# A change to a kernel

A Trainium2 kernel in raw Bass. Each change is traced through the code before it is run; then its result is given, and at the end why.

## The inputs

The reference program's inputs, by name, type and shape:

~~~text
x: float32 [8, 256, 256]
ctx_1024: float32 [8, 256, 256]
mask_BxS2_bk0: bool [8, 256]
mask_BxS2_ff1: float32 [8, 256]
g_xattn: float32 [2]
g_ffn: float32 [2]
L0_xattn_ln_x_w: float32 [256]
L0_xattn_ln_x_b: float32 [256]
L0_xattn_ln_l_w: float32 [256]
L0_xattn_ln_l_b: float32 [256]
L0_xattn_Wq: float32 [256, 512]
L0_xattn_Wkv: float32 [256, 1024]
L0_xattn_q_scale: float32 [64]
L0_xattn_k_scale: float32 [64]
L0_xattn_Wo: float32 [512, 256]
L0_xattn_ln_o_w: float32 [256]
L0_xattn_ln_o_b: float32 [256]
L0_ffn_Wq: float32 [256, 1024]
L0_ffn_bq: float32 [1024]
L0_ffn_Wk: float32 [256, 1024]
L0_ffn_bk: float32 [1024]
L0_ffn_Wv: float32 [256, 1024]
L0_ffn_bv: float32 [1024]
L0_ffn_Wr: float32 [256, 16]
L0_ffn_br: float32 [16]
L0_ffn_Wo: float32 [256, 256]
L0_ffn_bo: float32 [256]
L1_xattn_wq: float32 [256, 256]
L1_xattn_wk: float32 [256, 256]
L1_xattn_wv: float32 [256, 256]
L1_xattn_ln_gamma: float32 [256]
L1_xattn_ln_beta: float32 [256]
L1_xattn_dense_w: float32 [256, 256]
L1_xattn_dense_b: float32 [256]
L1_ffn_gate_w: float32 [256, 8]
L1_ffn_experts: float32 [8, 256, 256]
~~~

## The kernel

This version passes the check below. Parts that the changes do not touch are left out, as marked.

~~~python
from contextlib import ExitStack
import concourse.bass as bass
from concourse import mybir
F32 = mybir.dt.float32
F16 = mybir.dt.float16
I32 = mybir.dt.int32
U32 = mybir.dt.uint32
U8 = mybir.dt.uint8
ALU = mybir.AluOpType
ACT = mybir.ActivationFunctionType
AX = mybir.AxisListType.X
P = 128
B, S, D = 8, 256, 256
NT = S // P
ND = D // P
HA, DH = 8, 64
INNER = HA * DH
KV = 2 * S
KT = KV // P
UNITS = HA * NT
OFF = 1e30
NH_B, NA_B = 16, 4
ROW_B = 7 * DH + 2
BIAS_B = 11 * DH
HC, DC = 16, 16
HP_C = P // DC
E, M = 8, 32
SINKHORN = 8
class Chain:
    def __init__(self, eng, sem):
        self.eng, self.sem, self.base, self.n = eng, sem, 0, 0
    def step(self, ins):
        self.n += 1
        return ins.then_inc(self.sem, 1)
    def wait(self):
        if isinstance(self.base, int) and self.base + self.n <= 0:
            return
        self.eng.wait_ge(self.sem, self.base + self.n)
    def mark(self):
        self.per, self.n = self.n, 0
        return self.per
    def leave(self, base):
        self.base, self.n = 0, base
def need(eng, sem, value):
    if isinstance(value, int) and value <= 0:
        return
    eng.wait_ge(sem, value)
def build(nc, io, stages=4):
    with ExitStack() as ctx:
        def sb(name, shape, dt=F32):
            return ctx.enter_context(nc.sbuf_tensor(name, shape, dt))
        def sem(name):
            return ctx.enter_context(nc.semaphore(name))
        pe_, dve_, act_, pool_ = nc.tensor, nc.vector, nc.scalar, nc.gpsimd
        banks = [ctx.enter_context(nc.psum_tensor(f"bank{i}", [P, 512], F32)) for i in range(8)]
        def bank16(i):
            return banks[i][:, :].bitcast(F16)
        def heads(ap):
            return ap.rearrange("p (h d) -> p h d", d=DH)
        def across(ap, n):
            return ap.unsqueeze(2).broadcast_to([P, ap.shape[1], n])
# ... lines 62 to 80 left out
        ident = sb("ident", [P, P])
# ... lines 82 to 84 left out
        mask8 = sb("mask8", [P, B, S], U8)
        gates = sb("gates", [P, 4])
        wq_a = carve([P, ND, INNER], F32, h_flat, taken_h)
        wkv_a = carve([P, ND, 2 * INNER])
        wo_a = carve([P, INNER // P, D], F32, h_flat, taken_h)
# ... lines 90 to 96 left out
        xn_a = carve([P, KT, D])
        xT_a = carve([P, ND, KV])
# ... lines 99 to 107 left out
        mask_row = sb("mask_row", [P, KV])
# ... lines 109 to 114 left out
        o_a = carve([P, INNER], F32, h_flat, taken_h)
        oT_a = carve([P, INNER // P, P], F32, h_flat, taken_h)
        stat_o = sb("stat_o", [P, 6])
        mv_o = sb("mv_o", [P, 2])
        rstd_o = sb("rstd_o", [P, 2])
        y_a = carve([P, D], F32, h_flat, taken_h)
# ... lines 121 to 206 left out
        x_in = [sem(f"x_in{i}") for i in range(4)]
        c_in = [sem(f"c_in{i}") for i in range(4)]
        w_in = sem("w_in"); w2_in = sem("w2_in"); small_in = sem("small_in")
# ... lines 210 to 217 left out
        a_pT = [sem("a_pT_dve"), sem("a_pT_act")]; a_pv = sem("a_pv")
        a_on = sem("a_on"); a_oT_ps = sem("a_oT_ps"); a_oT = sem("a_oT"); a_wo_ps = sem("a_wo_ps")
# ... lines 220 to 292 left out
            def rstd(b):
                need(pool, c_var, b + 1)
                ch.step(pool_.tensor_tensor(rstd_c[:, 1, :], mv_c[:, :, 1], eps6[:, 0:6], ALU.add))
                ch.wait()
                ch.step(pool_.tensor_tensor(rstd_c[:, 0, :], rstd_c[:, 1, :], half[:, 0:6], ALU.pow))
                ch.wait()
                ch.step(pool_.tensor_tensor(rstd_c[:, 1, :], rstd_c[:, 0, :], mv_c[:, :, 0], ALU.mult))
                ch.wait()
                pool_.tensor_tensor(rstd_c[:, 1, :], rstd_c[:, 1, :], minus1[:, 0:6], ALU.mult).then_inc(c_rstd, 1)
# ... lines 302 to 306 left out
            def out_rstd(b):
                need(pool, c_yvar, b + 1)
                ch.step(pool_.tensor_tensor(rstd_y[:, 0, :], mv_y[:, :, 1], eps6[:, 0:NT], ALU.add))
                ch.wait()
                pool_.tensor_tensor(rstd_y[:, 1, :], rstd_y[:, 0, :], half[:, 0:NT], ALU.pow).then_inc(c_yrstd, 1)
            def residual(b):
                need(pool, c_yg, b + 1)
                ch.step(pool_.tensor_tensor(y_c[:, :, :], y_c[:, :, :],
                                            gated_rows[:, 1:2, :].broadcast_to([P, NT, D]), ALU.add))
                ch.wait()
                pool.sem_inc(held_pool, 1)
                xt = x_all[:, bass.ds(NT * b, NT), :]
                pool_.tensor_tensor(xt, xt, y_c[:, :, :], ALU.add).then_inc(c_x, 1)
# ... lines 320 to 342 left out
        def dve_late(dve, ch):
            def hold(semaphore, value):
                dve.wait_ge(semaphore, value)
                if not isinstance(value, int):
                    dve.sem_inc(held, 1)
# ... lines 348 to 383 left out
                def low(j):
                    need(dve, b_hi, NA_B * b + j + 1)
                    w, bank = head_w[:, par, j, :], banks[j % 2]
                    dve_.scalar_tensor_tensor(q_low[:, j, :], bank[:, 0:S], w[:, BIAS_B:BIAS_B + 1], q_high[:, j, :],
                                              ALU.add, ALU.subtract)
                    kl = k_both[DH:P, j, :]
                    dve_.scalar_tensor_tensor(kl, bank[DH:P, S:2 * S], w[DH:P, BIAS_B + 1:BIAS_B + 2], kl,
                                              ALU.add, ALU.subtract).then_inc(b_lo, 1)
                def maximum(j):
                    need(dve, b_s_ps, NA_B * b + j + 1)
                    dve_.tensor_reduce(negmax_b[:, j, :], banks[2 + j % 2][:, :].rearrange("p (t n) -> p t n", n=S),
                                       AX, ALU.max, negate=True).then_inc(b_max, 1)
                def copy_pT(j):
                    need(dve, b_pT_ps, NA_B * b + j + 1)
                    need(dve, b_pv, NA_B * b + j - 1)
                    dve_.tensor_copy(probsT[:, j % 2, :], banks[4 + j % 2][:, :]).then_inc(b_pT[0], 1)
# ... lines 400 to 437 left out
            def stats(b):
                need(dve, c_q_ps, b + 1)
                for t in range(NT):
                    ch.step(dve_.bn_stats(stat_c[:, t, :], banks[1][:, D * t:D * t + D]))
                need(dve, c_kv_ps, b + 1)
                for t in range(NT):
                    for w in range(2):
                        ch.step(dve_.bn_stats(stat_c[:, 2 + 2 * t + w, :], banks[2 + t][:, D * w:D * w + D]))
                hold(dve_steps, ch.base + ch.n)
                if not isinstance(b, int) or b:
                    hold(c_kvn, b)
                for i in range(6):
                    last = dve_.bn_aggr(mv_c[:, i, :], stat_c[:, i, :])
                last.then_inc(c_var, 1)
# ... lines 452 to 463 left out
            def own_queries(b):
                need(dve, c_relu, b + 1)
                dve_.tensor_scalar(qpT_c[:, :, :], qpT_c[:, :, :], 1e-6, None, ALU.add).then_inc(c_qp, 1)
                need(dve, c_qp, b + 1)
                need(dve, c_num_ps, b)
# ... lines 469 to 484 left out
            def own_sums(b):
# ... lines 486 to 495 left out
                last.then_inc(c_kvm, 1)
            def divide(b):
                need(dve, c_num_ps, b + 1)
                for dt in range(ND):
                    num = banks[6 + dt][:, 0:DC * (DC + 1)].rearrange("p (n e) -> p n e", e=DC + 1)
                    ch.step(dve_.tensor_scalar(den_c[:, dt, :], num[:, :, DC], 1e-6, None, ALU.add))
                ch.wait()
                ch.step(dve_.reciprocal(den_c[:, :, :], den_c[:, :, :]))
                ch.wait()
                need(dve, c_aT_ps, b)
                for dt in range(ND):
                    num = banks[6 + dt][:, 0:DC * (DC + 1)].rearrange("p (n e) -> p n e", e=DC + 1)
                    last = dve_.tensor_tensor(att_c[:, dt, :].rearrange("p (n e) -> p n e", e=DC), num[:, :, 0:DC],
                                              across(den_c[:, dt, :], DC), ALU.mult)
                last.then_inc(c_att, 1)
            def out_stats(b):
                need(dve, c_y_ps, b + 1)
                need(dve, c_x, b)
                ch.step(dve_.tensor_tensor(y_c[:, :, :], banks[5][:, :].rearrange("p (t n) -> p t n", n=D),
                                           norm_rows[:, 2:3, :].broadcast_to([P, NT, D]), ALU.add))
                ch.wait()
                for t in range(NT):
                    ch.step(dve_.bn_stats(stat_y[:, t, :], y_c[:, t, :]))
                hold(dve_steps, ch.base + ch.n)
                for t in range(NT):
                    last = dve_.bn_aggr(mv_y[:, t, :], stat_y[:, t, :])
                last.then_inc(c_yvar, 1)
            def out_norm(b):
                need(dve, c_yrstd, b + 1)
                for t in range(NT):
                    ch.step(dve_.tensor_scalar(y_c[:, t, :], y_c[:, t, :], mv_y[:, t, 0:1], rstd_y[:, 1, t:t + 1],
                                               ALU.subtract, ALU.mult))
                ch.wait()
                dve_.tensor_tensor(y_c[:, :, :], y_c[:, :, :], gated_rows[:, 0:1, :].broadcast_to([P, NT, D]),
                                   ALU.mult).then_inc(c_yg, 1)
            def turn(i, first=True, second=True, third=True):
                if second:
                    norm_q(i + 1)
# ... lines 534 to 630 left out
            for b in range(B):
                dve.wait_ge(e_o_ps, b + 1)
                xt = x_all[:, NT * b:NT * b + NT, :]
                dve_.scalar_tensor_tensor(xt, banks[2 + b % 2][:, :].rearrange("p (t n) -> p t n", n=D), gates[:, 3:4],
                                          xt, ALU.mult, ALU.add).then_inc(e_x, 1)
        def act_late(act):
            def copy_hT(n, sums):
# ... lines 638 to 644 left out
            def attend(b, par):
                def high(j):
                    need(act, b_qk_ps, NA_B * b + j + 1)
                    w, bank = head_w[:, par, j, :], banks[j % 2]
                    act_.activation(q_high[:, j, :], bank[:, 0:S], ACT.Identity, bias=w[:, BIAS_B:BIAS_B + 1])
                    act_.activation(k_both[:, j, :], bank[:, S:2 * S], ACT.Identity,
                                    bias=w[:, BIAS_B + 1:BIAS_B + 2]).then_inc(b_hi, 1)
                def exps(j):
                    need(act, b_max, NA_B * b + j + 1)
                    need(act, b_pT_ps, NA_B * b + j - 1)
                    for t in range(NT):
                        last = act_.activation(probs[:, j % 2, S * t:S * t + S], banks[2 + j % 2][:, S * t:S * t + S],
                                               ACT.Exp, bias=negmax_b[:, j, t:t + 1], scale=1.0,
                                               accum_out=rowsum_b[:, t, j:j + 1])
                    last.then_inc(b_ex, 1)
                def copy_pT(j):
                    need(act, b_pT_ps, NA_B * b + j + 1)
                    need(act, b_pv, NA_B * b + j - 1)
                    act_.activation(probsT[:, j % 2, :], banks[4 + j % 2][:, :], ACT.Copy).then_inc(b_pT[1], 1)
                high(0)
                high(1)
# ... lines 666 to 687 left out
            def copy_ctxT(b):
                need(act, c_cT_ps, b + 1)
                act_.activation(ctxT[:, :, :], banks[0][:, :].rearrange("p (k n) -> p k n", n=S), ACT.Copy)\
                    .then_inc(c_cT, 1)
# ... lines 692 to 713 left out
            def copy_attT(b):
                need(act, c_aT_ps, b + 1)
                act_.activation(attT_c[:, :, :], banks[5][:, :].rearrange("p (k n) -> p k n", n=S), ACT.Copy)\
                    .then_inc(c_aT, 1)
            def turn(i, first=True, second=True, third=True):
                if second:
                    norm_kv(i + 1)
# ... lines 721 to 737 left out
            for b in range(B):
                act.wait_ge(e_xg_ps, b + 1)
                act_.activation(xgT[:, :, :, b, :], banks[b % 2][:, :].rearrange("p (a e m) -> p a e m", a=ND, m=M),
                                ACT.Copy).then_inc(e_xg, 1)
            for e in range(1, E, 2):
                act.wait_ge(e_yT_ps, e + 1)
                act_.activation(yT[:, :, :, e, :], banks[4 + e % 4][:, :].rearrange("p (a b m) -> p a b m", a=ND, m=M),
                                ACT.Copy).then_inc(e_yT[1], 1)
            for b in range(B):
                act.wait_ge(e_y_ps, b + 1)
# ... lines 748 to 754 left out
        def pe_late(pe):
# ... lines 756 to 786 left out
                def scores_of(j):
                    need(pe, b_lo, NA_B * b + j + 1)
                    need(pe, b_ex, NA_B * b + j - 1)
                    for t in range(NT):
                        for v, q in enumerate((q_high, q_low)):
                            last = pe_.matmul(banks[2 + j % 2][:, S * t:S * t + S], q[:, j, P * t:P * t + P],
                                              k_both[:, j, :], start=v == 0, stop=v == 1)
                    last.then_inc(b_s_ps, 1)
                def transposes_p(j):
                    need(pe, b_ex, NA_B * b + j + 1)
                    need(pe, b_pT[j % 2], NA_B // 2 * b + j // 2)
                    for t in range(NT):
                        for k in range(NT):
                            last = pe_.transpose(banks[4 + j % 2][:, S * k + P * t:S * k + P * t + P],
                                                 probs[:, j % 2, S * t + P * k:S * t + P * k + P], ident[:, :])
                    last.then_inc(b_pT_ps, 1)
                def values(j):
                    need(pe, b_pT[j % 2], NA_B // 2 * b + j // 2 + 1)
                    if j == 0:
                        need(pe, b_v, b + 1)
                        need(pe, b_x, b)
                    for t in range(NT):
                        for k in range(NT):
                            at = D * t + DH * j
                            last = pe_.matmul(banks[7][:, at:at + DH],
                                              probsT[:, j % 2, S * k + P * t:S * k + P * t + P],
                                              v_b[:, k, DH * j:DH * j + DH], start=k == 0, stop=k == NT - 1)
                    last.then_inc(b_pv, 1)
# ... lines 815 to 860 left out
            def project(b, par):
                need(pe, c_cur, b + 1)
                for k in range(ND):
                    for t in range(NT):
                        last = pe_.transpose(banks[0][:, S * k + P * t:S * k + P * t + P],
                                             ctx_b[:, par, t, P * k:P * k + P], ident[:, :])
                last.then_inc(c_cT_ps, 1)
                for t in range(NT):
                    for k in range(ND):
                        last = pe_.matmul(banks[1][:, D * t:D * t + D], hT[:, par, k, P * t:P * t + P],
                                          w_c[:, 0, k, :], start=k == 0, stop=k == ND - 1)
                last.then_inc(c_q_ps, 1)
                need(pe, c_cT, b + 1)
                need(pe, c_kvn, b)
                for t in range(NT):
                    for k in range(ND):
                        last = pe_.matmul(banks[2 + t][:, :], ctxT[:, k, P * t:P * t + P], w_c[:, 1:3, k, :],
                                          start=k == 0, stop=k == ND - 1)
                last.then_inc(c_kv_ps, 1)
# ... lines 880 to 905 left out
            def transposes_att(b):
# ... lines 907 to 911 left out
                last.then_inc(c_aT_ps, 1)
            def out_project(b):
                need(pe, c_aT, b + 1)
                for t in range(NT):
                    for k in range(ND):
                        last = pe_.matmul(banks[5][:, D * t:D * t + D], attT_c[:, k, P * t:P * t + P],
                                          dense_c[:, k, :], start=k == 0, stop=k == ND - 1)
                last.then_inc(c_y_ps, 1)
            def turn(i, par, first=True, second=True, third=True):
                if third:
                    numerators(i)
# ... lines 923 to 1016 left out
        tok = "b (t p) d -> p (b t) d"
        rows = "(t p) n -> p t n"
        @block.sync
        def _(sp):
            x_v, c_v = io["x"].rearrange(tok, p=P), io["ctx_1024"].rearrange(tok, p=P)
            for i in range(4):
                sp.dma_start(c_all[:, 4 * i:4 * i + 4, :], c_v[:, 4 * i:4 * i + 4, :]).then_inc(c_in[i], 16)
                sp.dma_start(x_all[:, 4 * i:4 * i + 4, :], x_v[:, 4 * i:4 * i + 4, :]).then_inc(x_in[i], 16)
                if i == 0:
                    sp.dma_start(wkv_a[:, :, :], io["L0_xattn_Wkv"].rearrange(rows, p=P)).then_inc(w_in, 16)
                    sp.dma_start(wq_a[:, :, :], io["L0_xattn_Wq"].rearrange(rows, p=P)).then_inc(w_in, 16)
                if i == 1:
                    sp.dma_start(wo_a[:, :, :], io["L0_xattn_Wo"].rearrange(rows, p=P)).then_inc(w2_in, 16)
            sp.dma_start(head_tab[:, :, 0:6 * DH], io["head_weights"]).then_inc(b_in, 16)
            sp.dma_start(head_tab[:, :, 6 * DH:7 * DH],
                         io["L0_ffn_bv"].rearrange("(h d) -> h d", d=DH).unsqueeze(0).broadcast_to([P, NH_B, DH]))\
                .then_inc(b_in, 16)
            sp.dma_start(head_tab[:, :, 7 * DH:ROW_B], io["head_biases"]).then_inc(b_in, 16)
            sp.dma_start(w_router[:, :, :], io["L0_ffn_Wr"].rearrange(rows, p=P)).then_inc(b_in, 16)
            sp.dma_start(b_router[:, :], io["L0_ffn_br"].unsqueeze(0).broadcast_to([B, NH_B])).then_inc(b_in, 16)
            sp.dma_start(wo_b[:, :, :], io["L0_ffn_Wo"].rearrange(rows, p=P)).then_inc(b_in, 16)
            sp.dma_start(bo_b[:, :], io["L0_ffn_bo"].unsqueeze(0).broadcast_to([P, D])).then_inc(b_in, 16)
            for i, w in enumerate(("wq", "wk", "wv")):
                sp.dma_start(w_c[:, i, :, :], io[f"L1_xattn_{w}"].rearrange(rows, p=P)).then_inc(c_w_in, 16)
            sp.dma_start(dense_c[:, :, :], io["L1_xattn_dense_w"].rearrange(rows, p=P)).then_inc(c_w_in, 16)
            for i, w in enumerate(("ln_gamma", "ln_beta", "dense_b")):
                sp.dma_start(norm_rows[:, i, :], io[f"L1_xattn_{w}"].unsqueeze(0).broadcast_to([P, D]))\
                    .then_inc(c_w_in, 16)
            sp.dma_start(norm_cols[:, :, :], io["norm_cols"]).then_inc(c_w_in, 16)
            sp.dma_start(em[:, :], io["em"]).then_inc(c_w_in, 16)
            sp.dma_start(w_gate[:, :, :], io["L1_ffn_gate_w"].rearrange(rows, p=P)).then_inc(e_in, 16)
            sp.wait_ge(r_chosen, 1)
            sp.dma_start(chosen[0:1, :], chosen8[:, :]).then_inc(r_sent, 16)
            if stages > 3:
                sp.wait_ge(b_sel, B)
                sp.dma_start(w_exp[:, :, :, :], io["L1_ffn_experts"].rearrange("e (t p) n -> p e t n", p=P))\
                    .then_inc(e_in, 16)
            out_v = io["out"].rearrange(tok, p=P)
            if stages < 4:
                sp.wait_ge(*{1: (a_x, NT * B), 2: (b_x, B), 3: (c_x, B)}[stages])
                sp.dma_start(out_v, x_all[:, :, :]).then_inc(out_done, 16)
                sp.wait_ge(out_done, 16)
            else:
                for b in range(B):
                    sp.wait_ge(e_x, b + 1)
                    sp.dma_start(out_v[:, NT * b:NT * b + NT, :], x_all[:, NT * b:NT * b + NT, :]).then_inc(out_done, 16)
                sp.wait_ge(out_done, 16 * B)
        @block.gpsimd
        def _(pool):
# ... lines 1066 to 1093 left out
            ch.wait()
            pool_.tensor_copy(ident16[:, :], ident[:, :]).then_inc(ident_ready, 1)
            pool.wait_ge(small_in, SMALL * 16)
            pool.wait_ge(gates_ready, 1)
            ch.step(pool_.tensor_scalar(ln_o[:, :, :], ln_o[:, :, :], gates[:, 0:1], 1.0, ALU.mult, ALU.mult))
            start = ch.n
            def rstd(b):
                need(pool, a_var, b + 1)
                need(pool, a_xn, b)
                ch.step(pool_.tensor_tensor(tiny_a[:, 0, :], mv_a[:, :, 1], eps5[:, 0:KT], ALU.add))
                ch.wait()
                ch.step(pool_.tensor_tensor(rstd_a[:, :], tiny_a[:, 0, :], half[:, 0:KT], ALU.pow))
                ch.wait()
                lat, t = rstd_a[:, NT:KT], tiny_a[:, 1, NT:KT]
                ch.step(pool_.tensor_tensor(t, lat, lat, ALU.mult))
                ch.wait()
                ch.step(pool_.tensor_tensor(t, t, mv_a[:, NT:KT, 1], ALU.mult))
                ch.wait()
                ch.step(pool_.tensor_tensor(t, t, eps5[:, 0:NT], ALU.add))
                ch.wait()
                ch.step(pool_.tensor_tensor(t, t, half[:, 0:NT], ALU.pow))
                ch.wait()
                pool_.tensor_tensor(lat, lat, t, ALU.mult).then_inc(a_rstd, 1)
            def norms(b, i):
                need(pool, a_ss, 6 * b + i + 1)
                pool_.tensor_tensor(rnorm[:, i, :], sumsq[:, i, :], half[:, 0:HA], ALU.pow).then_inc(a_rn, 1)
            def low(b, i):
                need(pool, a_hi, 6 * b + i + 1)
                dst = kk16[:, i, :, :] if i < KT else qq16[:, i - KT, :, :]
                pool_.tensor_tensor(dst[:, :, DH:2 * DH], heads(normed[:, i % 2, :]), dst[:, :, 0:DH],
                                    ALU.subtract).then_inc(a_lo, 1)
            def out_rstd(b, qt):
                need(pool, a_ovar, NT * b + qt + 1)
                ch.step(pool_.tensor_tensor(rstd_o[:, 0:1], mv_o[:, 1:2], eps5[:, 0:1], ALU.add))
                ch.wait()
                pool_.tensor_tensor(rstd_o[:, 1:2], rstd_o[:, 0:1], half[:, 0:1], ALU.pow).then_inc(a_orstd, 1)
            def residual(b, qt):
                need(pool, a_y, NT * b + qt + 1)
                ch.step(pool_.tensor_tensor(y_a[:, :], y_a[:, :], ln_o[:, 0, :], ALU.mult))
                ch.wait()
                ch.step(pool_.tensor_tensor(y_a[:, :], y_a[:, :], ln_o[:, 1, :], ALU.add))
                ch.wait()
                pool.sem_inc(held_pool, 1)
                xt = x_all[:, NT * b + qt, :]
                pool_.tensor_tensor(xt, xt, y_a[:, :], ALU.add).then_inc(a_x, 1)
            def batch(b):
                rstd(b)
                for i in range(KT + NT + 1):
                    if i < KT + NT:
                        norms(b, i)
                    if i:
                        low(b, i - 1)
                for qt in range(NT):
                    out_rstd(b, qt)
                    residual(b, qt)
            ch.n = start
            batch(0)
            per = ch.n - start
            with pool.Fori(1, B) as b:
                ch.base, ch.n = start + per * b, 0
                batch(b)
            ch.leave(start + per * B)
            if stages > 1:
                pool_late(pool, ch)
        @block.vector
        def _(dve):
            ch = Chain(dve, dve_steps)
            ch.step(dve_.memset(mask_row[:, :], 0.0))
            dve.wait_ge(small_in, SMALL * 16)
            ch.step(dve_.tensor_tensor(qk_scale[:, 0, :], qk_scale[:, 0, :], qk_scale[:, 1, :], ALU.mult))
            start = ch.n
            def hold(semaphore, value):
                if isinstance(value, int) and value <= 0:
                    return
                dve.wait_ge(semaphore, value)
                if not isinstance(value, int):
                    dve.sem_inc(held, 1)
            def token_tile(b, t):
                return c_all[:, NT * b + t, :] if t < NT else x_all[:, NT * b + t - NT, :]
            def stats(b):
                for t in range(KT):
                    ch.step(dve_.bn_stats(stat_a[:, t, :], token_tile(b, t)))
                hold(dve_steps, ch.base + ch.n)
                hold(a_xn, b)
                for t in range(KT):
                    last = dve_.bn_aggr(mv_a[:, t, :], stat_a[:, t, :])
                last.then_inc(a_var, 1)
            def norm(b):
                need(dve, a_rstd, b + 1)
                need(dve, a_xT_ps, ND * b)
                for t in range(KT):
                    last = dve_.tensor_scalar(xn_a[:, t, :], token_tile(b, t), mv_a[:, t, 0:1], rstd_a[:, t:t + 1],
                                              ALU.subtract, ALU.mult)
                last.then_inc(a_xn, 1)
            def head_sums(b, i):
                need(dve, a_sq, 6 * b + i + 1)
                ch.step(dve_.tensor_reduce(sumsq[:, i, :], heads(square[:, i % 2, :]), AX, ALU.add))
                ch.wait()
                dve_.tensor_scalar(sumsq[:, i, :], sumsq[:, i, :], 1e-24, None, ALU.max).then_inc(a_ss, 1)
            def unit_norm(b, i):
                need(dve, a_rn, 6 * b + i + 1)
                need(dve, a_lo, 6 * b + i - 1)
                n = heads(normed[:, i % 2, :])
                ins = dve_.tensor_tensor(n, heads(banks[i][:, :]), across(rnorm[:, i, :], DH), ALU.mult)
                if i >= KT:
                    ch.step(ins)
                    ch.wait()
                    ins = dve_.tensor_tensor(n, n, qk_scale[:, 0:1, :].broadcast_to([P, HA, DH]), ALU.mult)
                ins.then_inc(a_kn, 1)
            def transposed(b, j):
                need(dve, a_kqT_ps, 8 * b + j + 1)
                if j < KT:
                    dst, src = kT16[:, :, P * j:P * j + P], j
                else:
                    qt, v = divmod(j - KT, 2)
                    dst, src = qT16[:, v, :, P * qt:P * qt + P], (4 + v if qt == 0 else v)
                dve_.tensor_copy(dst, bank16(src).rearrange("p (h n) -> p h n", h=HA)).then_inc(a_kqT, 1)
            def maximum(b, u):
                need(dve, a_ex, UNITS * b + u - 1)
                hold(a_s_ps, UNITS * b + u + 1)
                dve_.tensor_tensor_reduce(out=scores[:, u % 2, :], in0=banks[2 + u % 2][:, :], in1=mask_row[:, :],
                                          scale=-8.0, scalar=3e38, op0=ALU.add, op1=ALU.min,
                                          accum_out=negmax[:, u:u + 1]).then_inc(a_max, 1)
            def copy_pT(b, u):
                need(dve, a_pT_ps, UNITS * b + u + 1)
                need(dve, a_pv, UNITS * b + u - 1)
                dve_.tensor_copy(probsT[:, u % 2, :], banks[4 + u % 2][:, :]).then_inc(a_pT[0], 1)
            def divide(b, qt):
                need(dve, a_pv, UNITS * b + HA * (qt + 1))
                ch.step(dve_.reciprocal(recip_a[:, :], rowsum[:, HA * qt:HA * qt + HA]))
                ch.wait()
                need(dve, a_oT_ps, NT * b + qt)
                dve_.tensor_tensor(heads(o_a[:, :]), heads(banks[6 + qt][:, :]), across(recip_a[:, :], DH),
                                   ALU.mult).then_inc(a_on, 1)
            def out_stats(b, qt):
                need(dve, a_wo_ps, NT * b + qt + 1)
                ch.step(dve_.bn_stats(stat_o[:, :], banks[1][:, 0:D]))
                hold(dve_steps, ch.base + ch.n)
                dve_.bn_aggr(mv_o[:, :], stat_o[:, :]).then_inc(a_ovar, 1)
            def out_norm(b, qt):
                need(dve, a_orstd, NT * b + qt + 1)
                need(dve, a_x, NT * b + qt)
                dve_.tensor_scalar(y_a[:, :], banks[1][:, 0:D], mv_o[:, 0:1], rstd_o[:, 1:2], ALU.subtract,
                                   ALU.mult).then_inc(a_y, 1)
            def batch(b):
                stats(b)
                norm(b)
                ch.step(dve_.tensor_scalar(mask_row[:, 0:S], mask8[:, b, :], OFF, -OFF, ALU.mult, ALU.add))
                n = KT + NT
                for i in range(n + 1):
                    if i < n:
                        head_sums(b, i)
                    if i:
                        unit_norm(b, i - 1)
                    if i > 2:
                        transposed(b, i - 3)
                for j in range(n - 2, 8):
                    transposed(b, j)
                hold(dve_steps, ch.base + ch.n)
                maximum(b, 0)
                maximum(b, 1)
                for u in range(UNITS):
                    if u + 2 < UNITS:
                        maximum(b, u + 2)
                    if u % 2 == 0:
                        copy_pT(b, u)
                    if u == HA:
                        divide(b, 0)
                    if u == HA + 4:
                        out_stats(b, 0)
                    if u == HA + 5:
                        out_norm(b, 0)
                divide(b, 1)
                out_stats(b, 1)
                out_norm(b, 1)
            for i in range(4):
                dve.wait_ge(c_in[i], 16)
                dve.wait_ge(x_in[i], 16)
            batch(0)
            per = ch.n - start
            with dve.Fori(1, B) as b:
                ch.base, ch.n = start + per * b, 0
                batch(b)
            ch.leave(start + per * B)
            if stages > 1:
                dve_late(dve, ch)
        @block.scalar
        def _(act):
            def row(ap):
                return ap.unsqueeze(0).broadcast_to([P, ap.shape[0]])
            pre = "L0_xattn_"
            small = [(ln_cols[:, :, :], io["ln_cols"]),
                     (gates[:, 0:2], row(io["g_xattn"])), (gates[:, 2:4], row(io["g_ffn"])),
# ... lines 1287 to 1291 left out
                act.dma_start(dst, src).then_inc(small_in, 16)
            act.wait_ge(small_in, SMALL * 16)
            act_.activation(gates[:, :], gates[:, :], ACT.Tanh).then_inc(gates_ready, 1)
            def copy_xT(b):
                for dt in range(ND):
                    need(act, a_xT_ps, ND * b + dt + 1)
                    for part in range(2):
                        w, c = ln_cols[:, 2 * part, dt:dt + 1], ln_cols[:, 2 * part + 1, dt:dt + 1]
                        cut = slice(S * part, S * part + S)
                        last = act_.activation(xT_a[:, dt, cut], banks[6 + dt][:, cut], ACT.Identity, bias=c, scale=w)
                    last.then_inc(a_xT, 1)
            def squares(b, i):
                need(act, a_kq_ps, 6 * b + i + 1)
                need(act, a_ss, 6 * b + i - 1)
                act_.activation(square[:, i % 2, :], banks[i][:, :], ACT.Square).then_inc(a_sq, 1)
            def high(b, i):
                need(act, a_kn, 6 * b + i + 1)
                n = heads(normed[:, i % 2, :])
                if i < KT:
                    act_.activation(kk16[:, i, :, 0:DH], n, ACT.Copy).then_inc(a_hi, 1)
                else:
                    q = qq16[:, i - KT, :, :]
                    act_.activation(q[:, :, 0:DH], n, ACT.Copy)
                    act_.activation(q[:, :, 2 * DH:3 * DH], n, ACT.Copy).then_inc(a_hi, 1)
            def copy_v(b, t):
                need(act, a_v_ps, KT * b + t + 1)
                act_.activation(v_a[:, t, :], banks[6 + t % 2][:, :], ACT.Copy).then_inc(a_v, 1)
            def exps(b, u):
                need(act, a_max, UNITS * b + u + 1)
                need(act, a_pT_ps, UNITS * b + u - 1)
                act_.activation(probs[:, u % 2, :], scores[:, u % 2, :], ACT.Exp, bias=negmax[:, u:u + 1], scale=-1.0,
                                accum_out=rowsum[:, u:u + 1]).then_inc(a_ex, 1)
            def copy_pT(b, u):
                need(act, a_pT_ps, UNITS * b + u + 1)
                need(act, a_pv, UNITS * b + u - 1)
                act_.activation(probsT[:, u % 2, :], banks[4 + u % 2][:, :], ACT.Copy).then_inc(a_pT[1], 1)
            def copy_oT(b, qt):
                need(act, a_oT_ps, NT * b + qt + 1)
                need(act, a_wo_ps, NT * b + qt)
                act_.activation(oT_a[:, :, :], banks[0][:, :].rearrange("p (k n) -> p k n", n=P), ACT.Copy)\
                    .then_inc(a_oT, 1)
            def batch(b):
                copy_xT(b)
                n = KT + NT
                for i in range(n + 2):
                    if i < n:
                        squares(b, i)
                    if i > 1:
                        high(b, i - 2)
                for t in range(KT):
                    copy_v(b, t)
                exps(b, 0)
                for u in range(UNITS):
                    if u + 1 < UNITS:
                        exps(b, u + 1)
                    if u % 2:
                        copy_pT(b, u)
                    if u == HA + 2:
                        copy_oT(b, 0)
                copy_oT(b, 1)
            batch(0)
            with act.Fori(1, B) as b:
                batch(b)
            if stages > 1:
                act_late(act)
        @block.tensor
        def _(pe):
            def transposes_x(b):
                need(pe, a_xn, b + 1)
                need(pe, a_on, NT * b)
                for dt in range(ND):
                    for t in range(KT):
                        last = pe_.transpose(banks[6 + dt][:, P * t:P * t + P], xn_a[:, t, P * dt:P * dt + P],
                                             ident[:, :])
                    last.then_inc(a_xT_ps, 1)
            def project(bank, t, w, done):
                for k in range(ND):
                    last = pe_.matmul(banks[bank][:, :], xT_a[:, k, P * t:P * t + P], w[:, k, :], start=k == 0,
                                      stop=k == ND - 1)
                last.then_inc(done, 1)
            def project_kq(b, i):
                if i == 0:
                    need(pe, a_xT, ND * b + ND)
                    need(pe, a_oT, NT * b)
                    need(pe, a_y, NT * b)
                if i == 2:
                    need(pe, a_max, UNITS * b)
                if i == 4:
                    need(pe, a_pT[0], UNITS // 2 * b)
                    need(pe, a_pT[1], UNITS // 2 * b)
                if i < KT:
                    project(i, i, wkv_a[:, :, 0:INNER], a_kq_ps)
                else:
                    project(i, i - KT + NT, wq_a, a_kq_ps)
            def project_v(b, t):
                need(pe, a_v, KT * b + t - 1)
                project(6 + t % 2, t, wkv_a[:, :, INNER:], a_v_ps)
            def transposes_kq(b, j):
                if j < KT:
                    need(pe, a_lo, 6 * b + j + 1)
                    dst, src = bank16(j), kk16[:, j, :, :]
                else:
                    qt, v = divmod(j - KT, 2)
                    need(pe, a_lo, 6 * b + KT + qt + 1)
                    if j == KT + 1:
                        need(pe, a_kn, 6 * b + KT + NT)
                    if qt == 1:
                        need(pe, a_kqT, 8 * b + v + 1)
                    dst, src = bank16(4 + v if qt == 0 else v), qq16[:, qt, :, DH * v:DH * v + 2 * DH]
                for h in range(HA):
                    last = pe_.transpose(dst[:, P * h:P * h + P], src[:, h, :], ident16[:, :])
                last.then_inc(a_kqT_ps, 1)
            def scores_of(b, u):
                qt, h = divmod(u, HA)
                if u == 0:
                    need(pe, a_kqT, 8 * b + KT + 2)
                if u == HA:
                    need(pe, a_kqT, 8 * b + 8)
                if u >= 2:
                    need(pe, a_max, UNITS * b + u - 1)
                for v in range(2):
                    last = pe_.matmul(banks[2 + u % 2][:, :], qT16[:, v, h, P * qt:P * qt + P], kT16[:, h, :],
                                      start=v == 0, stop=v == 1)
                last.then_inc(a_s_ps, 1)
            def transposes_p(b, u):
                need(pe, a_ex, UNITS * b + u + 1)
                if u >= 2:
                    need(pe, a_pT[u % 2], UNITS // 2 * b + u // 2)
                for kt in range(KT):
                    last = pe_.transpose(banks[4 + u % 2][:, P * kt:P * kt + P], probs[:, u % 2, P * kt:P * kt + P],
                                         ident[:, :])
                last.then_inc(a_pT_ps, 1)
            def values(b, u):
                qt, h = divmod(u, HA)
                need(pe, a_pT[u % 2], UNITS // 2 * b + u // 2 + 1)
                if u == 0:
                    need(pe, a_v, KT * b + KT)
                for kt in range(KT):
                    last = pe_.matmul(banks[6 + qt][:, DH * h:DH * h + DH], probsT[:, u % 2, P * kt:P * kt + P],
                                      v_a[:, kt, DH * h:DH * h + DH], start=kt == 0, stop=kt == KT - 1)
                last.then_inc(a_pv, 1)
            def transposes_o(b, qt):
                need(pe, a_on, NT * b + qt + 1)
                for k in range(INNER // P):
                    last = pe_.transpose(banks[0][:, P * k:P * k + P], o_a[:, P * k:P * k + P], ident[:, :])
                last.then_inc(a_oT_ps, 1)
            def out_project(b, qt):
                need(pe, a_oT, NT * b + qt + 1)
                need(pe, a_y, NT * b + qt)
                for k in range(INNER // P):
                    last = pe_.matmul(banks[1][:, 0:D], oT_a[:, k, :], wo_a[:, k, :], start=k == 0,
                                      stop=k == INNER // P - 1)
                last.then_inc(a_wo_ps, 1)
            def batch(b):
                transposes_x(b)
                for i in range(KT + NT):
                    project_kq(b, i)
                project_v(b, 0)
                project_v(b, 1)
                for j in range(KT):
                    transposes_kq(b, j)
                project_v(b, 2)
                project_v(b, 3)
                for j in range(KT, 8):
                    transposes_kq(b, j)
                scores_of(b, 0)
                scores_of(b, 1)
                for u in range(UNITS):
                    if u + 2 < UNITS:
                        scores_of(b, u + 2)
                    transposes_p(b, u)
                    if u:
                        values(b, u - 1)
                    if u == HA + 1:
                        transposes_o(b, 0)
                    if u == HA + 3:
                        out_project(b, 0)
                values(b, UNITS - 1)
                transposes_o(b, 1)
                out_project(b, 1)
            pe.wait_ge(ident_ready, 1)
            pe.wait_ge(w_in, 32)
            pe.wait_ge(w2_in, 16)
            batch(0)
            with pe.Fori(1, B) as b:
                batch(b)
            if stages > 1:
                pe_late(pe)
SMALL = 8
def kernel(**inputs):
    import numpy as np
    import concourse.bacc as bacc
    from concourse.bass_utils import run_bass_kernel_spmd as run
    nc = bacc.Bacc("TRN2", target_bir_lowering=False, num_devices=1)
    arrays, io = {}, {}
    laid = {name: np.asarray(value) for name, value in inputs.items()}
# ... lines 1488 to 1495 left out
    for name, value in laid.items():
        a = np.ascontiguousarray(value)
        arrays[f"in_{name}"] = a
        io[name] = nc.dram_tensor(f"in_{name}", a.shape, mybir.dt.from_np(a.dtype), kind="ExternalInput").ap()
    io["out"] = nc.dram_tensor("out_0", (B, S, D), F32, kind="ExternalOutput").ap()
# ... lines 1501 to 1503 left out
~~~

## The check

Each version is built for the chip and then run in the instruction-level simulator with its race detector on. The run must end, and the outputs must be finite and agree with the reference within bounds. A version can fail by a data race, a semaphore race, a deadlock, NaN or inf, wrong values, a read of memory that it has not written, or a refusal by the build. The simulator fills memory that was never written with NaN and refuses most reads of bytes that still belong to an earlier tile. The race detector takes semaphore waits and drains, with what follows from them, as order. Queue order serves between TensorE's matmuls and transposes, except in the row-tile case below; on another engine it does not order a compute instruction's write after an earlier compute instruction's read, whatever the distance. It also counts as data races, when nothing orders them, two engines on one PSUM bank and 32-partition quadrant, reads included; two matmuls from different row tiles of one tiling mode into one bank and quadrant; and two Pool instructions in which different Q7 cores both read or both write the same 16 partitions, the cores being counted from each operand's start partition. A wait on an engine's compute instruction covers its earlier compute instructions. Most reads of SBUF or PSUM bytes last written under another tensor's name are refused, padding included.

## Change 1, to the kernel above

~~~diff
--- before.py
+++ after.py
@@ -1023,8 +1023,10 @@
                 sp.dma_start(c_all[:, 4 * i:4 * i + 4, :], c_v[:, 4 * i:4 * i + 4, :]).then_inc(c_in[i], 16)
                 sp.dma_start(x_all[:, 4 * i:4 * i + 4, :], x_v[:, 4 * i:4 * i + 4, :]).then_inc(x_in[i], 16)
                 if i == 0:
-                    sp.dma_start(wkv_a[:, :, :], io["L0_xattn_Wkv"].rearrange(rows, p=P)).then_inc(w_in, 16)
+                    wkv = io["L0_xattn_Wkv"].rearrange(rows, p=P)
+                    sp.dma_start(wkv_a[:, :, 0:INNER], wkv[:, :, 0:INNER]).then_inc(w_in, 16)
                     sp.dma_start(wq_a[:, :, :], io["L0_xattn_Wq"].rearrange(rows, p=P)).then_inc(w_in, 16)
+                    sp.dma_start(wkv_a[:, :, INNER:], wkv[:, :, INNER:]).then_inc(w_in, 16)
                 if i == 1:
                     sp.dma_start(wo_a[:, :, :], io["L0_xattn_Wo"].rearrange(rows, p=P)).then_inc(w2_in, 16)
             sp.dma_start(head_tab[:, :, 0:6 * DH], io["head_weights"]).then_inc(b_in, 16)
@@ -1136,23 +1138,31 @@
                 pool.sem_inc(held_pool, 1)
                 xt = x_all[:, NT * b + qt, :]
                 pool_.tensor_tensor(xt, xt, y_a[:, :], ALU.add).then_inc(a_x, 1)
-            def batch(b):
-                rstd(b)
+            def batch(b, first=False, last=False):
                 for i in range(KT + NT + 1):
                     if i < KT + NT:
                         norms(b, i)
                     if i:
                         low(b, i - 1)
-                for qt in range(NT):
-                    out_rstd(b, qt)
-                    residual(b, qt)
-            ch.n = start
-            batch(0)
-            per = ch.n - start
-            with pool.Fori(1, B) as b:
-                ch.base, ch.n = start + per * b, 0
+                    if i == 2 and not first:
+                        out_rstd(b - 1, 1)
+                if not first:
+                    residual(b - 1, 1)
+                if not last:
+                    rstd(b + 1)
+                out_rstd(b, 0)
+                residual(b, 0)
+            rstd(0)
+            batch(0, first=True)
+            fore, per = ch.n, 12
+            with pool.Fori(1, B - 1) as b:
+                ch.base, ch.n = fore + per * (b - 1), 0
                 batch(b)
-            ch.leave(start + per * B)
+                assert ch.n == per
+            ch.leave(fore + per * (B - 2))
+            batch(B - 1, last=True)
+            out_rstd(B - 1, 1)
+            residual(B - 1, 1)
             if stages > 1:
                 pool_late(pool, ch)
         @block.vector
@@ -1227,18 +1237,17 @@
                                    ALU.mult).then_inc(a_on, 1)
             def out_stats(b, qt):
                 need(dve, a_wo_ps, NT * b + qt + 1)
-                ch.step(dve_.bn_stats(stat_o[:, :], banks[1][:, 0:D]))
+                ch.step(dve_.bn_stats(stat_o[:, :], banks[1 + 4 * qt][:, 0:D]))
                 hold(dve_steps, ch.base + ch.n)
                 dve_.bn_aggr(mv_o[:, :], stat_o[:, :]).then_inc(a_ovar, 1)
             def out_norm(b, qt):
                 need(dve, a_orstd, NT * b + qt + 1)
                 need(dve, a_x, NT * b + qt)
-                dve_.tensor_scalar(y_a[:, :], banks[1][:, 0:D], mv_o[:, 0:1], rstd_o[:, 1:2], ALU.subtract,
+                dve_.tensor_scalar(y_a[:, :], banks[1 + 4 * qt][:, 0:D], mv_o[:, 0:1], rstd_o[:, 1:2], ALU.subtract,
                                    ALU.mult).then_inc(a_y, 1)
-            def batch(b):
-                stats(b)
-                norm(b)
-                ch.step(dve_.tensor_scalar(mask_row[:, 0:S], mask8[:, b, :], OFF, -OFF, ALU.mult, ALU.add))
+            def batch(b, first=False, last=False):
+                if not first:
+                    divide(b - 1, 1)
                 n = KT + NT
                 for i in range(n + 1):
                     if i < n:
@@ -1247,8 +1256,13 @@
                         unit_norm(b, i - 1)
                     if i > 2:
                         transposed(b, i - 3)
-                for j in range(n - 2, 8):
-                    transposed(b, j)
+                    if i == 2 and not first:
+                        out_stats(b - 1, 1)
+                    if i == 3 and not first:
+                        out_norm(b - 1, 1)
+                ch.step(dve_.tensor_scalar(mask_row[:, 0:S], mask8[:, b, :], OFF, -OFF, ALU.mult, ALU.add))
+                transposed(b, KT)
+                transposed(b, KT + 1)
                 hold(dve_steps, ch.base + ch.n)
                 maximum(b, 0)
                 maximum(b, 1)
@@ -1257,24 +1271,37 @@
                         maximum(b, u + 2)
                     if u % 2 == 0:
                         copy_pT(b, u)
+                    if u == 1:
+                        transposed(b, KT + 2)
+                        transposed(b, KT + 3)
+                    if u == 2 and not last:
+                        stats(b + 1)
+                    if u == HA - 2 and not last:
+                        norm(b + 1)
                     if u == HA:
                         divide(b, 0)
                     if u == HA + 4:
                         out_stats(b, 0)
                     if u == HA + 5:
                         out_norm(b, 0)
-                divide(b, 1)
-                out_stats(b, 1)
-                out_norm(b, 1)
-            for i in range(4):
+            dve.wait_ge(c_in[0], 16)
+            dve.wait_ge(x_in[0], 16)
+            stats(0)
+            norm(0)
+            for i in range(1, 4):
                 dve.wait_ge(c_in[i], 16)
                 dve.wait_ge(x_in[i], 16)
-            batch(0)
-            per = ch.n - start
-            with dve.Fori(1, B) as b:
-                ch.base, ch.n = start + per * b, 0
+            batch(0, first=True)
+            fore, per = ch.n, 17
+            with dve.Fori(1, B - 1) as b:
+                ch.base, ch.n = fore + per * (b - 1), 0
                 batch(b)
-            ch.leave(start + per * B)
+                assert ch.n == per, ch.n
+            ch.leave(fore + per * (B - 2))
+            batch(B - 1, last=True)
+            divide(B - 1, 1)
+            out_stats(B - 1, 1)
+            out_norm(B - 1, 1)
             if stages > 1:
                 dve_late(dve, ch)
         @block.scalar
@@ -1298,7 +1325,7 @@
                     for part in range(2):
                         w, c = ln_cols[:, 2 * part, dt:dt + 1], ln_cols[:, 2 * part + 1, dt:dt + 1]
                         cut = slice(S * part, S * part + S)
-                        last = act_.activation(xT_a[:, dt, cut], banks[6 + dt][:, cut], ACT.Identity, bias=c, scale=w)
+                        last = act_.activation(xT_a[:, dt, cut], banks[dt][:, cut], ACT.Identity, bias=c, scale=w)
                     last.then_inc(a_xT, 1)
             def squares(b, i):
                 need(act, a_kq_ps, 6 * b + i + 1)
@@ -1328,18 +1355,20 @@
             def copy_oT(b, qt):
                 need(act, a_oT_ps, NT * b + qt + 1)
                 need(act, a_wo_ps, NT * b + qt)
-                act_.activation(oT_a[:, :, :], banks[0][:, :].rearrange("p (k n) -> p k n", n=P), ACT.Copy)\
+                act_.activation(oT_a[:, :, :], banks[4 * qt][:, :].rearrange("p (k n) -> p k n", n=P), ACT.Copy)\
                     .then_inc(a_oT, 1)
-            def batch(b):
-                copy_xT(b)
+            def batch(b, first=False, last=False):
                 n = KT + NT
                 for i in range(n + 2):
                     if i < n:
                         squares(b, i)
+                    if i == 1 and not first:
+                        copy_oT(b - 1, 1)
                     if i > 1:
                         high(b, i - 2)
-                for t in range(KT):
-                    copy_v(b, t)
+                    if i >= n - 1:
+                        copy_v(b, i - n + 1)
+                copy_v(b, KT - 1)
                 exps(b, 0)
                 for u in range(UNITS):
                     if u + 1 < UNITS:
@@ -1348,20 +1377,25 @@
                         copy_pT(b, u)
                     if u == HA + 2:
                         copy_oT(b, 0)
-                copy_oT(b, 1)
-            batch(0)
-            with act.Fori(1, B) as b:
+                if not last:
+                    copy_xT(b + 1)
+            copy_xT(0)
+            batch(0, first=True)
+            with act.Fori(1, B - 1) as b:
                 batch(b)
+            batch(B - 1, last=True)
+            copy_oT(B - 1, 1)
             if stages > 1:
                 act_late(act)
         @block.tensor
         def _(pe):
             def transposes_x(b):
                 need(pe, a_xn, b + 1)
-                need(pe, a_on, NT * b)
+                need(pe, a_oT, NT * (b - 1) + 1)
+                need(pe, a_y, NT * (b - 1) + 1)
                 for dt in range(ND):
                     for t in range(KT):
-                        last = pe_.transpose(banks[6 + dt][:, P * t:P * t + P], xn_a[:, t, P * dt:P * dt + P],
+                        last = pe_.transpose(banks[dt][:, P * t:P * t + P], xn_a[:, t, P * dt:P * dt + P],
                                              ident[:, :])
                     last.then_inc(a_xT_ps, 1)
             def project(bank, t, w, done):
@@ -1372,13 +1406,12 @@
             def project_kq(b, i):
                 if i == 0:
                     need(pe, a_xT, ND * b + ND)
-                    need(pe, a_oT, NT * b)
-                    need(pe, a_y, NT * b)
                 if i == 2:
                     need(pe, a_max, UNITS * b)
                 if i == 4:
-                    need(pe, a_pT[0], UNITS // 2 * b)
-                    need(pe, a_pT[1], UNITS // 2 * b)
+                    need(pe, a_oT, NT * b)
+                if i == 5:
+                    need(pe, a_y, NT * b)
                 if i < KT:
                     project(i, i, wkv_a[:, :, 0:INNER], a_kq_ps)
                 else:
@@ -1433,48 +1466,61 @@
             def transposes_o(b, qt):
                 need(pe, a_on, NT * b + qt + 1)
                 for k in range(INNER // P):
-                    last = pe_.transpose(banks[0][:, P * k:P * k + P], o_a[:, P * k:P * k + P], ident[:, :])
+                    last = pe_.transpose(banks[4 * qt][:, P * k:P * k + P], o_a[:, P * k:P * k + P], ident[:, :])
                 last.then_inc(a_oT_ps, 1)
             def out_project(b, qt):
                 need(pe, a_oT, NT * b + qt + 1)
                 need(pe, a_y, NT * b + qt)
                 for k in range(INNER // P):
-                    last = pe_.matmul(banks[1][:, 0:D], oT_a[:, k, :], wo_a[:, k, :], start=k == 0,
+                    last = pe_.matmul(banks[1 + 4 * qt][:, 0:D], oT_a[:, k, :], wo_a[:, k, :], start=k == 0,
                                       stop=k == INNER // P - 1)
                 last.then_inc(a_wo_ps, 1)
-            def batch(b):
-                transposes_x(b)
+            def batch(b, first=False, last=False):
                 for i in range(KT + NT):
                     project_kq(b, i)
+                    if i == 0 and not first:
+                        transposes_o(b - 1, 1)
+                    if i == 1 and not first:
+                        out_project(b - 1, 1)
                 project_v(b, 0)
                 project_v(b, 1)
-                for j in range(KT):
-                    transposes_kq(b, j)
+                transposes_kq(b, 0)
+                transposes_kq(b, 1)
                 project_v(b, 2)
+                transposes_kq(b, 2)
+                transposes_kq(b, 3)
                 project_v(b, 3)
-                for j in range(KT, 8):
-                    transposes_kq(b, j)
+                transposes_kq(b, KT)
+                transposes_kq(b, KT + 1)
                 scores_of(b, 0)
                 scores_of(b, 1)
                 for u in range(UNITS):
                     if u + 2 < UNITS:
                         scores_of(b, u + 2)
                     transposes_p(b, u)
+                    if u == 1:
+                        transposes_kq(b, KT + 2)
+                        transposes_kq(b, KT + 3)
                     if u:
                         values(b, u - 1)
                     if u == HA + 1:
                         transposes_o(b, 0)
                     if u == HA + 3:
+                        if first:
+                            pe.wait_ge(w2_in, 16)
                         out_project(b, 0)
+                    if u == UNITS - 2 and not last:
+                        transposes_x(b + 1)
                 values(b, UNITS - 1)
-                transposes_o(b, 1)
-                out_project(b, 1)
             pe.wait_ge(ident_ready, 1)
-            pe.wait_ge(w_in, 32)
-            pe.wait_ge(w2_in, 16)
-            batch(0)
-            with pe.Fori(1, B) as b:
+            transposes_x(0)
+            pe.wait_ge(w_in, 16 * 3)
+            batch(0, first=True)
+            with pe.Fori(1, B - 1) as b:
                 batch(b)
+            batch(B - 1, last=True)
+            transposes_o(B - 1, 1)
+            out_project(B - 1, 1)
             if stages > 1:
                 pe_late(pe)
 SMALL = 8
~~~

### Trace

**1. Hunks, in order.**
- sync: `wkv_a` is loaded in two halves; `w_in` now totals 48.
- Pool: `batch` is rotated. `rstd(b + 1)` runs inside batch b; `out_rstd(b - 1, 1)` and `residual(b - 1, 1)` run in the next batch; `fore`, `per = 12`.
- DVE `out_stats`/`out_norm`: bank `1 + 4 * qt`, so 1 or 5.
- DVE `batch`: `divide(b-1,1)` comes first, `out_stats(b-1,1)` at i=2, `out_norm(b-1,1)` at i=3. `mask_row` is written later, `transposed` 6 and 7 move to u=1, `stats(b+1)` to u=2, `norm(b+1)` to u=6; `per = 17`.
- ACT: `copy_xT` reads banks 0/1, `copy_oT` reads bank `4 * qt`. `copy_v` is interleaved and `copy_xT(b+1)` comes last.
- PE `transposes_x`: banks 0/1, waits on `a_oT` and `a_y`.
- PE `project_kq`: the `a_oT` wait moves to i=4 and the `a_y` wait to i=5; the `a_pT` waits go.
- PE `batch`: order rotated; `w2_in` is waited on before the first `out_project`.

**2. Weights.** Three DMAs add 48 to `w_in`, and `pe.wait_ge(w_in, 16 * 3)` requires all of them, so no partial count is used. `wo_a` is first read in `out_project(0, 0)`, after `pe.wait_ge(w2_in, 16)`. Both halves of `wkv_a` are written under that name. Closed.

**3. Chain counts.** Pool per middle batch: `out_rstd` 1 twice, `residual` 2 twice, `rstd` 6. Sum 12, matching the assert. DVE: `divide` 2, `head_sums` 6, `unit_norm` 2 (i=4,5), `out_stats` 2, mask 1, `stats` 4. Sum 17. `fore + per * (B - 2)` is the base of the last batch. The counts agree.

**4. Batch 0, banks 0 and 1.** `transposes_x(0)` has wait values of -1, which `need` skips. `copy_xT(0)` reads both banks and raises `a_xT` to 2; `project_kq(0, 0)` waits for 2. `transposes_kq(0, 6)` and `(0, 7)` write banks 0 and 1 after `a_kqT` 1 and 2, the evacuations of j=0 and j=1. `scores_of(0, 8)` waits for `a_kqT` 8 at PE u=6, so `transposes_o(0, 0)` at u=9 finds bank 0 read out. `transposes_x(1)` at u=14 waits for `a_oT` 1 (bank 0 read by `copy_oT(0, 0)`) and `a_y` 1 (bank 1 read by `out_norm(0, 0)`). No unordered pair appears here.

**5. Batch 0, progress through the projections.** Can `project_v(0, 2)` stick on `a_v` 1? `copy_v(0, 0)` follows `high(0, 3)`, which needs `unit_norm(0, 3)` at DVE i=4. Before it stands only `transposed(0, 0)`, fed by `transposes_kq(0, 0)`, already issued ahead of `project_v(0, 2)`. `project_v(0, 3)` needs `a_v` 2, hence `unit_norm(0, 4)` at i=5, behind `transposed(0, 1)`; also fed. Batch 0 has no previous-batch tail, so `out_norm` at i=3 is absent.

**6. Batch 0, attention.** DVE u=1 waits for `a_kqT_ps` 7 and 8 after `maximum(0, 3)`. PE issues those transposes after `transposes_p(0, 1)`, whose `a_ex` 2 needs only `maximum(0, 1)`. `stats(1)` at u=2 waits for `a_xn` 1, already given. `norm(1)` waits for `a_rstd` 2; Pool reaches `rstd(1)` directly after its six `low` calls. The next `transposes_x(1)` gets `a_xn` 2. Batch 0 ends with `a_kqT_ps` = 8, `a_y` = 1, `a_oT` = 1.

**7. Batch 1, the delayed output for query tile 1.** PE: `project_kq(1, 0)`, then `transposes_o(0, 1)` waits for `a_on` 2, supplied by `divide(0, 1)` at the head of DVE's batch. Bank 4 was last read by `copy_pT(0, 14)`, earlier on DVE, so `a_on` covers it. `project_kq(1, 1)` runs, then `out_project(0, 1)` waits for `a_oT` 2. ACT gives that at i=1 after `squares(1, 1)`, whose `a_kq_ps` 8 is the projection just before. Bank 5's last reader raised `a_pT[1]`, awaited by `values(0, 15)`. `a_wo_ps` becomes 2, and DVE's `out_stats(0, 1)` at i=2 can run. `project_kq(1, 4)` needs `a_oT` 2: met.

**8. Who raises `a_y` to 2 for `project_kq(1, 5)`?** The PE line is `if i == 5: need(pe, a_y, NT * b)`, value 2. It has reached 1; the next increment is in `out_norm(0, 1)`. In DVE's loop body at i=3 the order is `head_sums(1, 3)`, `unit_norm(1, 2)`, then `if i > 2: transposed(b, i - 3)`, and only then `if i == 3 and not first: out_norm(b - 1, 1)`. `transposed(1, 0)` executes `need(dve, a_kqT_ps, 8 * b + j + 1)`, value 9.

**9. Can `a_kqT_ps` reach 9 meanwhile?** Batch 0 gave exactly eight increments, j=0..7. The ninth is `transposes_kq(1, 0)`, issued on PE after all six `project_kq` calls and `project_v(1, 0)`, `(1, 1)`. PE is stopped at the wait before `project_kq(1, 5)`. The wait sits in PE's instruction stream, so later transposes are not issued past it. The cycle is complete: PE waits for `a_y` 2, behind DVE's wait for `a_kqT_ps` 9, behind PE's wait. No other printed increment of either semaphore exists for these counts: `a_y` comes only from `out_norm`, `a_kqT_ps` only from `transposes_kq`.

**10. Does Pool or ACT offer a way out?** Pool's `out_rstd(0, 1)` follows `low(1, 1)` at i=2 and gives `a_orstd` 2, which `out_norm` would accept, but DVE never gets there. Of its `squares` calls ACT can finish `squares(1, 4)` at most if its inputs come, and raises neither semaphore. The cycle depends on no timing.

**11. Remaining places.** `mask_row` in batch 1 is rewritten after waits that follow PE's `a_max` 16 wait through `a_kq_ps` and `a_sq`, so the old readers are covered. `rstd_a` is rewritten only after `a_xn` b+1. The last batch and the stages after it are not reached. Parts of `pool_late` and `act_late` are left out and do not bear on this.

**12. Weighing.** Batch 0 shows no race, and the tail accesses of batch 1 up to the stop are ordered by `a_on`, `a_oT` and `a_wo_ps`. The cycle in steps 8 and 9 is certain on every schedule, in the first trip of the `Fori` loops. A hang is the forecast, with PE at `a_y` >= 2 and DVE at `a_kqT_ps` >= 9.

Verdict before the run: it deadlocks (chance of passing: 3 in 100).

### Result

The version deadlocked.

~~~text
DeadlockException: Deadlock detected!
simulate(): machine quiescent with 16 timeline(s) still parked — deadlock:
  Core 0: PE waits for DVE, DVE waits for PE.
  The program has branches, so an instruction said to be still to come may never run.
  Core 0: PE is stuck at I-3934 (Matmult, kernel.py:1403): a_y (Sem148) is 1 and must be >= 2. DVE I-1345 (TensorScalarPtr, kernel.py:1246) would add 1, but comes 2 instructions after I-1342, where DVE is stuck; 4 more instructions would add to it.
  Core 0: DVE is stuck at I-1342 (TensorCopy, kernel.py:1220): a_kqT_ps (Sem131) is 8 and must be >= 9. PE I-3958 (Matmult, kernel.py:1435) would add 1, but comes 15 instructions after I-3934, where PE is stuck; 15 more instructions would add to it.
  Core 0: ACT is stuck at I-2861 (EventSemaphore, just before kernel.py:1333): a_kq_ps (Sem124) is 11 and must be >= 12. PE I-3901 (Matmult, kernel.py:1403) adds 1 on each pass of its loop, and PE is stuck in that loop at I-3934; 11 more instructions would add to it.
~~~

## Trying a fix

Steps 8 and 9 found this fault. PE at line 1403 is `project_kq(1, 5)` with `a_y` 1 of 2; DVE at line 1220 is `transposed(1, 0)` with `a_kqT_ps` 8 of 9. The repair must issue `out_norm(b - 1, 1)` before `transposed(b, 0)`, keeping the wait that protects bank 5.

~~~diff
--- before.py
+++ after.py
@@ -1255,10 +1255,10 @@
                     if i:
                         unit_norm(b, i - 1)
-                    if i > 2:
-                        transposed(b, i - 3)
                     if i == 2 and not first:
                         out_stats(b - 1, 1)
                     if i == 3 and not first:
                         out_norm(b - 1, 1)
+                    if i > 2:
+                        transposed(b, i - 3)
                 ch.step(dve_.tensor_scalar(mask_row[:, 0:S], mask8[:, b, :], OFF, -OFF, ALU.mult, ALU.add))
                 transposed(b, KT)
~~~

`out_norm(0, 1)` needs `a_orstd` 2, which Pool gives after `low(1, 1)`; that rests only on projections up to `project_kq(1, 3)`. Its `a_x` 1 is already given. Then `a_y` reaches 2, PE issues `project_kq(1, 5)` and later feeds `transposed(1, 0)`. Chain counts stay 12 and 17, and bank 5 is still read before it is overwritten. The remaining risk is the handover to later stages, whose first waits are partly left out. Chance of passing: 83 in 100.

The patched version passed the check.

The run confirms that the reorder ends the deadlock and that no other fault stops the check; the patched version was not run on a chip. It cures the fault and gives up nothing of the change. The forecast's "rests only on projections up to `project_kq(1, 3)`" is false: `a_orstd` 2 also needs `a_ovar` 2, hence `out_project(0, 1)`. By the code, `out_norm` directly after `out_stats` at i = 2 would also serve; that is untried.

## Why change 1 failed

The deciding rule is that a wait stops everything behind it in its own engine's stream. Before the change, `out_norm(b, 1)` closed each DVE batch, so no wait of the next batch stood ahead of it. The Trainium skill's page on debugging hangs names an unsatisfiable set of semaphore waits as a usual cause, so a chip would hang too (not run).

The trace in hindsight. The forecast of the trace was right, and steps 8 and 9 decided it; both values and the stop in the first loop trip match the message. Step 10's limit of `squares(1, 4)` agrees with `a_kq_ps` at 11. The chain counts in step 3 recount to 12 and 17.

The message confirms that PE and DVE got through batch 0, as steps 4 to 6 argued, and that PE got past `out_project(0, 1)`, as step 7 said. The patched version passed, so the cycle hid no second fault that the check finds. The decision did not rest on left-out lines.

To carry over. When a rotated loop moves one batch's tail into the next batch, list for each delayed increment the waits that now precede it on its engine, and check that none needs an instruction behind the wait which that increment serves.
